# A change to a kernel

A Trainium2 kernel in raw Bass. Each change is traced through the code before it is run; then its result is given, and at the end why.

## The inputs

From the reference program:

~~~python
kernel_name = 'mk_hybrid_d1_jaxref_r8_52f1ac'
~~~

The reference program's inputs, by name, type and shape:

~~~text
L0_attn_a_x: float32 [1, 2048, 256]
L0_attn_a_Wq: float32 [256, 256]
L0_attn_a_bq: float32 [256]
L0_attn_a_Wk: float32 [64, 256]
L0_attn_a_bk: float32 [64]
L0_attn_a_Wv: float32 [64, 256]
L0_attn_a_bv: float32 [64]
L0_attn_a_Wo: float32 [256, 256]
L0_attn_a_bo: float32 [256]
L0_attn_b_Wq: float32 [256, 256]
L0_attn_b_Wk: float32 [256, 256]
L0_attn_b_Wv: float32 [256, 256]
L0_attn_b_Wo: float32 [256, 256]
L0_ffn_gate_W_packed: int32 [2048, 128]
L0_ffn_gate_scales: float32 [2048, 8]
L0_ffn_up_W_packed: int32 [2048, 128]
L0_ffn_up_scales: float32 [2048, 8]
L0_ffn_down_W_packed: int32 [256, 1024]
L0_ffn_down_scales: float32 [256, 64]
~~~

## The kernel

This version passes the check below. Parts that the changes do not touch are left out, as marked.

~~~python
from contextlib import ExitStack
import numpy as np
import concourse.bass as bass
from concourse import mybir
F32 = mybir.dt.float32
F32R = mybir.dt.float32r
I32 = mybir.dt.int32
BF16 = mybir.dt.bfloat16
ALU = mybir.AluOpType
ACT = mybir.ActivationFunctionType
AX = mybir.AxisListType
P = 128
S = 2048
D = 256
NB = S // P
KC = D // P
TW = 512
NT = S // TW
BT = TW // P
HD = 16
NHEAD = 16
GH = 4
NG = NHEAD // GH
QROWS = 3 * HD
HALF = 64
MAXROW = HALF - 1
MASKED = -1.0e30
F = 2048
# ... lines 29 to 32 left out
VC = 32
WCH = 6 * P
class Tools:
    phases = 0
    whole = None
# ... lines 38 to 40 left out
        self.at = Tools.phases
    def sb(self, name, shape, dt=F32):
        return self.ctx.enter_context(self.nc.sbuf_tensor(f"{name}_{self.at}", shape, dt))
    def ps(self, name, shape, dt=F32):
        return self.ctx.enter_context(self.nc.psum_tensor(f"{name}_{self.at}", shape, dt))
    def sem(self, name):
        return Tools.whole.enter_context(self.nc.semaphore(f"{name}_{self.at}"))
ONE = 1
def start_from_one(eng, sems):
    for sem in sems:
        eng.sem_inc(sem, ONE)
def hold(eng, per, sem, value):
    eng.wait_ge(sem, ONE + value)
# ... lines 54 to 59 left out
class Carve:
    def __init__(self, plain, rounded):
        self.regions, self.at = {False: plain, True: rounded}, {False: 0, True: 0}
    def take(self, shape, dt=F32):
        n, kind = 1, dt == F32R
        for d in shape:
            n *= d
        part = self.regions[kind][:, self.at[kind]:self.at[kind] + n]
        self.at[kind] += n
        if dt == I32:
            part = part.bitcast(dt)
        names = "abcd"[:len(shape)]
        sizes = {k: d for k, d in zip(names, shape)}
        return part if len(shape) == 1 else part.rearrange(f"p ({' '.join(names)}) -> p {' '.join(names)}", **sizes)
class Dequant:
    def __init__(self, t, carve, io, per):
        self.io, self.per = io, per
# ... lines 77 to 80 left out
        self.wv, self.wt = (carve.take((2 * NI,)) for _ in range(2))
        self.st = [carve.take((2, WCH), F32R) for _ in range(2)]
        self.s_ld = [t.sem(f"s_dq_ld{i}") for i in range(2)]
        self.s_st = [t.sem(f"s_dq_st{i}") for i in range(2)]
        self.s_x, self.s_c, self.s_wv, self.s_hl = (t.sem(n) for n in ("s_dq_x", "s_dq_c", "s_dq_wv", "s_dq_hl"))
# ... lines 86 to 102 left out
    def transpose(self, pe, j, part, out):
        pe.wait_ge(self.s_wv, j + 1)
        for c in range(3):
            at = (3 * part + c) * P
            last = pe.transpose(out[:, c * P:(c + 1) * P], self.wv[:, at:at + P], self.per["ident"][:, :])
        return last
# ... lines 109 to 111 left out
    def values(self, pool, s_f, count):
        flat = lambda x: x[:, :, :].rearrange("p n k -> p (n k)")
        r1, r2, mf, sf = self.r1[:, :], self.r2[:, :], self.mf[:, :], self.sf[:, :]
        CH = 8
        for j in range(NF):
            n, b = j, j % 2
            done = [0]
            def step(op):
                op.then_inc(self.s_c, 1)
                done[0] += 1
                pool.wait_ge(self.s_c, n * CH + done[0])
            pool.wait_ge(self.s_x, n + 1)
            if n + 2 < NF:
                self.load(pool, n + 2)
            pool.tensor_copy(mf, flat(self.mg)).then_inc(self.s_c, 1)
            done[0] += 1
            pool.tensor_scalar(r1, flat(self.mg), 4.0, -16.0, ALU.max, ALU.add).then_inc(self.s_c, 1)
            done[0] += 1
            pool.tensor_scalar(r2, flat(self.mg), 6.0, 2.0, ALU.max, ALU.mult).then_inc(self.s_c, 1)
            done[0] += 1
            step(pool.tensor_scalar(sf, flat(self.sg), -1.0, 0.5, ALU.mult, ALU.add))
            step(pool.tensor_tensor(r1, r1, r2, ALU.add))
            step(pool.tensor_tensor(mf, mf, r1, ALU.add))
            step(pool.tensor_tensor(mf, mf, sf, ALU.mult))
            sc = self.per["scales"][:, bass.ds(n, 1), :].rearrange("p o s -> p (o s)")
            pool.tensor_tensor(self.wv[:, :].rearrange("p (s n) -> p s n", n=BLK),
                               self.mf[:, :].rearrange("p (s n) -> p s n", n=BLK),
                               sc.unsqueeze(2).to_broadcast([P, 24, BLK]), ALU.mult).then_inc(self.s_wv, 1)
            pool.wait_ge(s_f, count(j))
            if j >= 2:
                pool.wait_ge(self.s_st[b], 16 * (j // 2))
            pool.tensor_copy(self.st[b][:, 0, :], self.wt[:, :]).then_inc(self.s_c, 1)
            pool.wait_ge(self.s_c, (n + 1) * CH)
            pool.tensor_tensor(self.st[b][:, 1, :], self.wt[:, :], self.st[b][:, 0, :].bitcast(F32),
                               ALU.subtract).then_inc(self.s_hl, 1)
            pool.wait_ge(self.s_hl, n + 1)
            pool.dma_start(self.per["w_scr"][bass.ds(n, 1), :, :].rearrange("o p n -> p (o n)"),
                           self.st[b][:, :, :].bitcast(F32).rearrange("p a n -> p (a n)")).then_inc(self.s_st[b], 16)
        for b in range(2):
            pool.wait_ge(self.s_st[b], 16 * NF // 2)
class NormT:
    def __init__(self, nc, t, per, slots):
        self.nc, self.per, self.slots = nc, per, slots
# ... lines 155 to 159 left out
        self.s_c, self.s_xn, self.s_t, self.s_h, self.s_l = (t.sem(n) for n in ("ln_c", "ln_xn", "ln_t", "ln_h", "ln_l"))
    def stats(self, dve, tile):
        x, st, mv = self.per["x"], self.st, self.mv
        blocks = range(tile * BT, (tile + 1) * BT)
        done = tile * 14
        def chained(op, k):
            op.then_inc(self.s_c, 1)
            dve.wait_ge(self.s_c, done + k)
# ... lines 168 to 173 left out
    def scales(self, dve, tile):
        mv, done = self.mv, tile * 14
        def chained(op, k):
            op.then_inc(self.s_c, 1)
            dve.wait_ge(self.s_c, done + k)
# ... lines 179 to 187 left out
    def norm(self, dve, tile):
        for b in range(BT):
# ... lines 190 to 192 left out
            dve.tensor_scalar(self.xn[:, b, :], self.per["x"][:, blk, :], self.mv[:, blk, 0:1],
                              self.sm[:, 1, blk:blk + 1], ALU.subtract, ALU.mult).then_inc(self.s_xn, 1)
    def turn(self, pe, blk):
# ... lines 196 to 199 left out
        for k in range(KC):
            op = pe.transpose(self.slots[blk % n][:, k, :], self.xn[:, blk % BT, k * P:(k + 1) * P], self.per["ident"][:, :])
        op.then_inc(self.s_t, 1)
    def part(self, hl, blk):
        return self.xnt[:, hl, :, blk * P:(blk + 1) * P]
    def high(self, act, blk):
        act.wait_ge(self.s_t, blk + 1)
        act.activation(self.part(0, blk), self.slots[blk % len(self.slots)][:, :, :], ACT.Copy).then_inc(self.s_h, 1)
    def low(self, dve, blk):
        dve.wait_ge(self.s_h, blk + 1)
        dve.tensor_tensor(self.part(1, blk), self.slots[blk % len(self.slots)][:, :, :], self.part(0, blk).bitcast(F32),
                          ALU.subtract).then_inc(self.s_l, 1)
    def wait_tile(self, eng, tile):
        eng.wait_ge(self.s_l, (tile + 1) * BT)
    def parts(self, k, cols):
        return self.xnt[:, 0, k, cols], self.xnt[:, 1, k, cols]
SLACK = 14
LEAD = 24
# ... lines 218 to 225 stand in the diff
    order = [(g, t) for g in range(NG) for t in (range(NT) if g % 2 == 0 else range(NT - 1, -1, -1))]
    pairs = [("M", g, t, qb, p, c) for g, t in order for qb in range(BT) for p in range(2) for c in range(t + 1)]
    first, ends, total = [], [], 0
    for g, t in order:
        first.append(total)
        total += BT * GH * (t + 1)
        ends.append(total)
    def ahead(s):
        tail = len(order) - NT
        if s < first[1]:
            return min(ends[1], LEAD + (ends[1] - LEAD) * s // (first[1] - 6))
        for k in range(1, len(order) - 1):
            if first[k] <= s < first[k + 1] and (k < NT - 1 or k >= tail):
# ... lines 239 to 241 left out
    plan, made, rows, turns = [], 0, [], []
    def after(x):
        if x[3:6] == (BT - 1, 1, x[2]):
            rows.append([("R", x[1], x[2]), 2 if x[1:3] == (0, 0) else 4])
    def pass_rows():
        for r in list(rows):
            r[1] -= 1
            if r[1] < 0:
                plan.append(r[0])
                rows.remove(r)
    def both_halves():
        x = pairs[made // 2]
        plan.extend([x + (0,), x + (1,)])
        after(x)
        pass_rows()
        return made + 2
    def pass_turns():
        for o in turns:
            o[1] -= 1
    def opening(t, counts, beside=(), after_turn=()):
        nonlocal made
        laid = relayout(t - 1, extra) if t else []
        items = projection(t, extra)
        for k, y in enumerate(items):
# ... lines 266 to 292 stand in the diff
        for kb in range(BT * (t + 1)):
            chunk, place = divmod(step - 13, 9)
            if extra and 0 <= chunk < NF and place == 0:
                plan.append(("X", chunk))
            k = step % (BT * NT * (NT + 1) // 2) - (3 if g else 8)
            if g + 1 < NG and 0 <= k < LOADS:
                plan.append(("LD", g + 1, k))
            if step in turned:
                due.append(turned[step])
            done = late.pop(0) if len(late) == LATE else None
# ... lines 303 to 310 stand in the diff
                        turns.append([("O",) + done[:2], 3])
                while rows and rows[0][0][1:] == (g, t):
                    pass_rows()
                due += later.get(s, [])
                if made % 2 == 0:
                    plan += due + [o for o, n in turns if n < 0]
                    due, turns = [], [o for o in turns if o[1] >= 0]
                plan.append(("S", g, t, kb, h))
                if made < ahead(s) or made % 2:
                    x = pairs[made // 2]
                    plan.append(x + (1 - h % 2,))
                    made += 1
                    if made % 2 == 0:
                        after(x)
                s += 1
                pass_rows()
                while made % 2 == 0 and made + 1 < ahead(s) - 1:
                    if g == 0:
                        plan.append(("FM", 2))
                    made = both_halves()
            if extra and chunk >= 0 and place == 8:
                plan.extend([("T", chunk, 0), ("T", chunk, 1)])
# ... lines 333 to 341 stand in the diff
        self.per, self.layer = per, layer
        self.shared = layer == "a"
        self.NKP = 1 if self.shared else 2
        self.VW = VC if self.shared else GH * VC
        self.qt = [c.take((2, S), F32R) for c in carves]
        self.kt = [c.take((self.NKP, S), F32R) for c in carves]
        self.vg = [c.take((NB, self.VW)) for c in carves]
        self.s_clr = t_.sem("s_clear")
        self.n_clear = 2
# ... lines 351 to 354 left out
    def load(self, sp, g, k, sem):
        u, HI, LO = g % 2, 0, 1
        if k < LOADS - 1:
            h, j, key = k // 6, k // 2 % 3, k % 2 == 1
            to = slice(HALF * h + j * HD, HALF * h + (j + 1) * HD)
            scr = self.per["k_scr" if key else "q_scr"][((HI, LO, HI) if key else (LO, HI, HI))[j], :, :]
            scr = scr.rearrange("(p e r) s -> e r p s", p=2, r=HD)
            src = scr[g, :, 0:1, :] if key and self.shared else scr[2 * g + h, :, :, :]
# ... lines 363 to 366 left out
        sp.dma_start(dst, src).then_inc(sem, 16)
class TileNorm:
    def __init__(self, t, per):
        self.per = per
# ... lines 371 to 374 left out
        self.s_c, self.s_xn, self.s_nb = t.sem("ln_c"), t.sem("ln_xn"), t.sem("ln_bias")
# ... lines 376 to 389 left out
    def scales(self, dve, tile, end):
        c = slice(tile * BT, end * BT)
        ve, y, r = (self.sm[:, k, c] for k in range(3))
        self.chained(dve, dve.tensor_scalar(ve, self.mv[:, c, 1], EPS, None, ALU.add))
        self.chained(dve, dve.tensor_scalar(r.bitcast(I32), ve.bitcast(I32), 1, None, ALU.logical_shift_right))
        self.chained(dve, dve.tensor_scalar(y.bitcast(I32), r.bitcast(I32), -1.0, float(0x5F375A00), ALU.mult, ALU.add))
        for k in range(3):
            self.chained(dve, dve.tensor_tensor(r, ve, y, ALU.mult))
            self.chained(dve, dve.scalar_tensor_tensor(out=r, in0=r, scalar=-0.5, in1=y, op0=ALU.mult, op1=ALU.mult))
            self.chained(dve, dve.scalar_tensor_tensor(out=y, in0=r, scalar=1.5, in1=y, op0=ALU.add, op1=ALU.mult))
# ... lines 400 to 402 left out
        act.activation(out, self.per["x"][:, blk, :], ACT.Identity, bias=self.nb[:, blk:blk + 1],
                       scale=self.sm[:, 1, blk:blk + 1]).then_inc(self.s_xn, 1)
def attention_block(nc, io, per, layer):
    rope = layer == "a"
    extra = rope
    with ExitStack() as ctx:
        t_ = Tools(nc, ctx)
        NPR = 4
# ... lines 411 to 417 stand in the diff
        early, late = Carve(*region), Carve(*region)
        heads = Heads(t_, [Carve(*unit), late], per, layer)
        shared, NKP = heads.shared, heads.NKP
        dq = Dequant(t_, late, io, per) if extra else None
        praw = t_.sb("probs", [P, NPR * GH * TW])
        probs = Carve(praw, None)
        pr = [probs.take((GH, TW)) for _ in range(NPR)]
        nat = Carve(praw, None).take((3, D))
        nat_late = t_.sb("nat_late", [P, 4, D]) if rope else None
        xnt = [early.take((2, KC, TW), F32R) for _ in range(2)]
        xn = early.take((BT, D))
        NST = 3 if rope else 2
        width_st = TW if rope else 2 * TW
        hi, lo = ([early.take((width_st,), F32R) for _ in range(NST)] for _ in range(2))
        sel = early.take((4, P), F32R)
        vst = [early.take((BT, NV, VC)) for _ in range(2)]
        if rope:
            cos, sin = early.take((S,)), early.take((S,))
# ... lines 436 to 441 stand in the diff
        ot = t_.sb("o_t", [P, TW])
        pad = t_.sb("key_pad", [P, 1])
        rc = [t_.sb(f"recip{i}", [P, BT * GH]) for i in range(2)]
        ln = TileNorm(t_, per)
        ring = [t_.ps(f"ring{i}", [P, 2, TW]) for i in range(2)]
        ps_s = [t_.ps(f"ps_s{i}", [P, TW]) for i in range(NSB)]
        ps_o = t_.ps("ps_o", [P, TW])
        qt, kt, vg = ([x[g % 2] for g in range(NG)] for x in (heads.qt, heads.kt, heads.vg))
        q_scr, k_scr, v_scr = per["q_scr"], per["k_scr"], per["v_scr_" + layer]
        x, wt = per["x"], per["wt_" + layer]
        s_ld = t_.sem("s_group_in")
        s_sel, s_pad = t_.sem("s_select"), t_.sem("s_key_pad")
        s_rf, s_rd, s_neg, s_s, s_e, s_pv, s_ot, s_rc = (t_.sem(n) for n in (
            "s_ring_full", "s_ring_done", "s_neg", "s_scores", "s_exp", "s_pv", "s_ot", "s_recip"))
        s_row = [t_.sem(f"s_max_row{u}") for u in range(2)]
        s_h, s_hi, s_vz, s_v0 = (t_.sem(n) for n in ("s_high", "s_part_hi", "s_v_zero", "s_v_first"))
        s_out = [t_.sem(f"s_part_out{i}") for i in range(NST)]
        s_vd = [t_.sem(f"s_v_out{i}") for i in range(2)]
        if rope:
            s_m, s_id, s_wrot, s_add, s_lo = (t_.sem(n) for n in ("s_memset", "s_ident", "s_w_rot", "s_rope_sum", "s_part_lo"))
            s_wl = [t_.sem(f"s_w_in{i}") for i in range(2)]
# ... lines 463 to 468 stand in the diff
        def places(steps):
            return {y: n for n, y in enumerate(steps)}
        def second(y):
            return y[0] == "M" and (y[:6] in seen or seen.add(y[:6]))
        scored_kinds = ("S", "R", "T", "RL")
        seen = set()
# ... lines 475 to 481 stand in the diff
        def part_no(y):
            return y[1] * NF_T + y[2]
        half = [slice(HALF * h, HALF * (h + 1)) for h in range(2)]
        plain = [slice(HALF * h, HALF * h + MAXROW) for h in range(2)]
        shifted = half
        ident, above, below = per["half_ident"], per["above"], per["below"]
        w_groups = [(0, 3, 0), (3, 2, 3), (5, 4, 0), (9, 4, 4)]
        w_landed = [16 * 4, 16 * 2, 16 * 6, 16 * 10]
        def weights(g, part):
            first, n, at = w_groups[g]
            w = per["wt_a"] if first < 5 else per["wt_b"]
            return w[:, part, :, at * P:(at + n) * P].rearrange("p k (c n) -> p c k n", c=n)
        def weights_turned(g, slot):
            n = w_groups[g][1]
            return slot[:, :, :].rearrange("p a n -> p (a n)")[:, 0:n * D].rearrange("p (c k n) -> p c k n", c=n, k=KC)
        def tile_turned(slot):
            return slot[:, :, :].rearrange("p a n -> p (a n)").rearrange("p (b k n) -> p b k n", b=BT, k=KC)
        def tile_part(t, part):
            return xnt[t % 2][:, part, :, :].rearrange("p k (b n) -> p b k n", b=BT)
        def feats(f):
            return (f * P, 64 if f == 2 else P)
        def v_block(slot, b):
            return slot[:, :, :].rearrange("p a n -> p (a n)")[:, b * VN:(b + 1) * VN]
        block = ctx.enter_context(nc.Block())
        def width(t, kb):
            return P * max(0, kb - BT * t)
# ... lines 508 to 528 left out
        def _(sp):
            if rope:
# ... lines 531 to 534 left out
                whole = pairs("a_wq") + [None] + halves("a_wo") + pairs("b_wq") + pairs("b_wk") + halves("b_wv") + halves("b_wo")
                xv = io["x"].rearrange("o (b p) d -> p (o b) d", p=P)
                for c in range(2):
                    sp.dma_start(nat[:, c, :], whole[c]).then_inc(s_wl[0], 16)
# ... lines 539 to 551 left out
            def scratch(t, f):
# ... lines 553 to 555 left out
                sp.wait_ge(s_lo if rope else s_rd, n + 1 if rope else ringed[("PJ", t, f)] + 1)
                scr = k_scr if f == NF_T - 1 else q_scr
                for a, part in enumerate((hi, lo)):
                    if rope:
                        skip, count = (HD, 64) if f == 2 else (2 * HD, P)
# ... lines 561 to 566 left out
            for y in plan:
                if y[0] == "PJ":
                    scratch(y[1], y[2])
                elif y[0] == "VJ":
                    t = y[1]
                    sp.wait_ge(s_rd, ringed[y] + 1)
                    sp.dma_start(v_scr[t * BT:(t + 1) * BT, :, heads.VW:].rearrange("b p n -> p b n"),
                                 vst[t % 2][:, :, heads.VW // VC:, :].rearrange("p b h d -> p b (h d)")).then_inc(s_vd[t % 2], 16)
                elif y[0] == "WL":
                    g = y[1]
                    if g > 1:
                        sp.wait_ge(s_rf, ringed[("W", g - 1)] + 1)
                    at, n, _ = w_groups[g]
                    for c in range(n):
                        sp.dma_start(nat_late[:, c, :], whole[at + c]).then_inc(s_wl[1], 16)
                elif y[0] == "LD":
                    _, g, k = y
                    if k == 0 and g == 1:
                        sp.wait_ge(heads.s_clr, heads.n_clear)
                        for t in range(NT):
                            written(sp, t)
                    elif k == 0:
                        gone = order[(g - 1) * NT - 1]
                        sp.wait_ge(s_pv, pvs[("PV",) + gone + (BT * (gone[1] + 1) - 1,)] + 1)
# ... lines 591 to 601 left out
        def _(pe):
            def slot(y):
                n = ringed[y[:6]]
                if n >= 2:
                    pe.wait_ge(s_rd, n - 1)
# ... lines 607 to 614 left out
            def columns(w, k, at, n):
                return w[:, 0, k, at:at + n], w[:, 1, k, at:at + n]
# ... lines 617 to 621 left out
            for y in plan:
# ... lines 623 to 626 left out
                elif y[0] == "W":
# ... lines 628 to 635 left out
                    for c in range(n):
                        for k in range(KC):
                            op = pe.transpose(dst[:, c, k, :], (nat_late if g else nat)[:, c, k * P:(k + 1) * P], per["ident"][:, :])
                    op.then_inc(s_rf, 1)
                elif y[0] == "TU":
                    t = y[1]
                    out = tile_turned(slot(y))
                    for b in range(BT):
                        pe.wait_ge(ln.s_xn, t * BT + b + 1)
                        for k in range(KC):
                            op = pe.transpose(out[:, b, k, :], xn[:, b, k * P:(k + 1) * P], per["ident"][:, :])
                    op.then_inc(s_rf, 1)
                elif y[0] == "PJ":
                    _, t, f = y
                    if f == 0:
                        pe.wait_ge(s_rd, ringed[("TU", t)] + 1)
# ... lines 652 to 657 stand in the diff
                        for k in range(KC):
                            op = split3(pe, out[0:count, a, :], columns(w, k, at, count), parts(t, k), k == 0, k == KC - 1)
# ... lines 660 to 671 stand in the diff
                    n = part_no(("PJ", t, f))
                    b = n % NST
                    if n == 0:
                        pe.wait_ge(s_sel, 5)
                    pe.wait_ge(s_lo if rope else s_rd, n + 1 if rope else ringed[("PJ", t, f)] + 1)
                    out = bank(y)
                    cols = slice(a * TW, (a + 1) * TW)
                    key = f == NF_T - 1
                    pe.matmul(out[:, :], sel[0:2 * HD, 3 if key else 0, :], lo[b][0:2 * HD, cols], start=True, stop=False)
                    pe.matmul(out[:, :], sel[0:2 * HD, 2 if key else 1, :], hi[b][0:2 * HD, cols],
                              start=False, stop=True).then_inc(s_s, 1)
                elif y[0] == "M":
                    _, g, t, qb, p, c, h = y
                    if (qb, p, c) == (0, 0, 0):
                        if g:
# ... lines 687 to 693 stand in the diff
                    w = TW if c < t else (qb + 1) * P
                    q0 = t * TW + qb * P
                    op = pe.matmul(out[:, h, 0:w], qt[g][plain[h], p, q0:q0 + P],
                                   kt[g][plain[h], p % NKP, c * TW:c * TW + w], start=True, stop=c < t)
                    if c == t:
                        for a in range(2):
                            op = pe.matmul(out[:, h, w - P:w], ident[half[h], a, :], above[half[h], a, :],
                                           start=False, stop=a == 1)
                    if y in ends:
                        op.then_inc(s_rf, 1)
                elif y[0] == "R":
# ... lines 705 to 707 left out
                    for b in range(BT):
                        last = pe.transpose(out[0:GH, b * P:(b + 1) * P], neg[rank[g, t] % 2][:, b, :], per["ident"][:, :])
                    last.then_inc(s_s, 1)
                elif y[0] == "T":
                    dq.transpose(pe, y[1], y[2], bank(y)).then_inc(s_s, 1)
                elif y[0] == "S":
                    _, g, t, kb, h = y
                    out = bank(y)
                    if kb == 0 and h == 0:
# ... lines 717 to 719 left out
                    w0 = width(t, kb)
                    diagonal = kb >= BT * t
                    op = pe.matmul(out[:, 0:TW - w0], kt[g][shifted[h % 2], (h // 2) % NKP, kb * P:(kb + 1) * P],
                                   qt[g][shifted[h % 2], h // 2, t * TW + w0:(t + 1) * TW],
                                   start=True, stop=not diagonal)
                    if diagonal:
                        for a in range(2):
                            op = pe.matmul(out[:, 0:P], ident[half[h % 2], a, :], below[half[h % 2], a, :],
                                           start=False, stop=a == 1)
                    op.then_inc(s_s, 1)
                elif y[0] == "PV":
                    _, g, t, kb, part = y
# ... lines 732 to 743 stand in the diff
                    _, g, t = y
                    pe.wait_ge(s_ot, rank[g, t] + 1)
                    out = slot(y)
                    for b in range(BT):
                        last = pe.transpose(out[:, 0, b * P:(b + 1) * P], ot[:, b * P:(b + 1) * P], per["ident"][:, :])
                    last.then_inc(s_rf, 1)
        @block.scalar
        def _(act):
            if rope:
# ... lines 753 to 755 left out
            def rotated():
                act.wait_ge(s_rd, ringed[("W", 0)] + 1)
                for hl in range(2):
                    for k in range(KC):
                        for n, src, dst in ((D, 0, 0), (64, D, D)):
                            w = wt[:, hl, k, src:src + n].bitcast(F32).rearrange("p (i j) -> p i j", j=2)
                            r = wrot[:, hl, k, dst:dst + n].rearrange("p (i j) -> p i j", j=2)
                            act.activation(r[:, :, 0], w[:, :, 1], ACT.Copy, scale=-1.0)
                            op = act.activation(r[:, :, 1], w[:, :, 0], ACT.Copy)
                op.then_inc(s_wrot, 1)
            for y in plan:
                if y[0] == "W":
                    act.wait_ge(s_rf, ringed[y] + 1)
                    act.activation(weights(y[1], 0), weights_turned(y[1], ring[ringed[y] % 2]), ACT.Copy).then_inc(s_h, 1)
                elif y[0] == "N":
                    t = y[1]
                    act.wait_ge(ln.s_nb, scaled[t])
                    if t:
                        act.wait_ge(s_rf, ringed[("TU", t - 1)] + 1)
                    for b in range(BT):
                        ln.norm(act, xn[:, b, :], t * BT + b)
                elif y[0] == "TU":
                    act.wait_ge(s_rf, ringed[y] + 1)
                    act.activation(tile_part(y[1], 0), tile_turned(ring[ringed[y] % 2]), ACT.Copy).then_inc(s_h, 1)
                    if rope and y[1] == 0:
                        rotated()
                elif y[0] == "PJ":
                    n = part_no(y)
                    b = n % NST
                    if n >= NST:
# ... lines 786 to 791 stand in the diff
                        act.wait_ge(s_rf, ringed[y] + 1)
                        act.activation(hi[b], ring[ringed[y] % 2][:, :, :].rearrange("p a n -> p (a n)"), ACT.Copy).then_inc(s_hi, 1)
                if y[0] in scored_kinds:
                    act.wait_ge(s_s, scored[y] + 1)
                    src = ps_s[scored[y] % NSB]
                if y[0] == "R":
                    k = rows[y]
                    if k >= 2:
                        act.wait_ge(s_row[k % 2], 32 * (k // 2))
                    act.activation(row[k % 2][:, :], src[0:GH, :], ACT.Copy).then_inc(s_e, 1)
                elif y[0] == "T":
                    dq.fetch(act, y[1], y[2], src).then_inc(s_e, 1)
                elif y[0] == "RL":
                    _, t, f, a = y
                    cols = slice(t * TW, (t + 1) * TW)
                    if f < NF_T - 1:
                        dst = heads.qt[0][:, f if rope else a, cols]
                        act.activation(dst, src[:, :], ACT.Copy).then_inc(s_e, 1)
                    else:
                        if (t, a) == (0, 0):
                            act.wait_ge(s_pad, 1)
                        act.activation(heads.kt[0][:, a, cols], src[:, :], ACT.Identity, bias=pad[:, 0:1]).then_inc(s_e, 1)
                elif y[0] == "S":
                    _, g, t, kb, h = y
                    n = pvs[("PV", g, t, kb)]
                    w0 = width(t, kb)
# ... lines 818 to 824 stand in the diff
                        before = ("O",) + order[k - 1]
                        act.wait_ge(s_rf, ringed[before] + 1)
                    act.activation(ot[:, :], ps_o[:, :], ACT.Copy).then_inc(s_ot, 1)
        @block.gpsimd
        def _(pool):
            def masks():
                whole = per["ident"]
                pool.memset(whole[:, :], 0.0).then_inc(s_m, 1)
                pool.wait_ge(s_m, 1)
                pool.affine_select(out=whole[:, :], in_=whole[:, :], compare_op=ALU.not_equal, fill=1.0,
# ... lines 835 to 837 left out
                pool.memset(ident[:, :, :], 0.0).then_inc(s_m, 1)
# ... lines 839 to 858 left out
            def selections():
                picks = ((0, slice(0, 1), False), (1, slice(1, 3), False), (2, slice(0, 3, 2), True), (3, slice(1, 2), True))
                pool.memset(sel[:, :, :].bitcast(F32), 0.0).then_inc(s_sel, 1)
                pool.wait_ge(s_sel, 1)
                for i, js, key in picks:
                    dst = sel[0:2 * HD, i, :].rearrange("p (h j d) -> p h j d", h=2, d=HD)[:, :, js, :]
                    n = len(range(4)[js])
                    if key and shared:
                        src = per["ident"][0:2 * HD, 0:HD].unsqueeze(1).unsqueeze(1).to_broadcast([2 * HD, 2, n, HD])
                    else:
                        src = per["ident"][0:2 * HD, 0:2 * HD].rearrange("p (h d) -> p h d", h=2).unsqueeze(2).to_broadcast([2 * HD, 2, n, HD])
                    pool.tensor_copy(dst, src).then_inc(s_sel, 1)
                pool.tensor_tensor(pad[:, :], per["ident"][:, MAXROW:MAXROW + 1], per["ident"][:, P - 1:P], ALU.add).then_inc(s_pad, 1)
            if rope:
                masks()
            selections()
            for i in range(2):
                pool.memset(vst[i][:, :, :, HD:HD + 1], 1.0).then_inc(s_vz, 1)
# ... lines 877 to 896 stand in the diff
            written(pool, NT - 1)
            pool.wait_ge(s_e, laid_out(NT - 1))
            pool.wait_ge(s_v0, NT)
            heads.clear(pool, 1)
            if extra:
                for j in range(2):
                    dq.load(pool, j)
                dq.values(pool, s_e, lambda j: scored[("T", j, 1)] + 1)
        @block.vector
        def _(dve):
            def chunk_max(y, n):
                _, g, t, qb, p, c = y
                w = TW if c < t else (qb + 1) * P
                dve.tensor_reduce(mp[rank[y[1:3]] % 2][:, qb, 2 * p:2 * p + 2, c], ring[n % 2][:, :, 0:w], AX.X, ALU.max).then_inc(s_rd, 1)
# ... lines 911 to 915 left out
            def normalize(g, t, n):
# ... lines 917 to 920 left out
                dst = per["att"][:, t * BT:(t + 1) * BT, g * GH * HD:(g + 1) * GH * HD]
                dve.tensor_tensor(dst.rearrange("p b (h d) -> p b h d", h=GH), o[:, :, :, 0:HD],
                                  rc[k % 2][:, :].rearrange("p (q h) -> p q h", q=BT).unsqueeze(3).to_broadcast([P, BT, GH, HD]),
                                  ALU.mult).then_inc(s_rd, 1)
            def signed_bias():
                dve.wait_ge(s_bias, 16 * 13)
                for r, c in ((P, slice(0, 2)), (64, slice(2, 3))):
# ... lines 928 to 930 left out
            def rope_parts(y):
                _, t, f = y
                n, count = part_no(y), feats(f)[1]
                cols = slice(t * TW, (t + 1) * TW)
                src = ring[ringed[y] % 2]
                if n == 0:
                    signed_bias()
                    dve.wait_ge(s_rope, 16 * 2)
                if n >= 2:
                    dve.wait_ge(s_lo, n - 1)
# ... lines 941 to 946 stand in the diff
                n = ringed.get(y[:6])
                if y[0] == "LS":
                    if rope:
                        dve.wait_ge(s_x[y[1]], 16)
                    ln.stats(dve, y[1])
                elif y[0] == "LC":
                    ln.scales(dve, *y[1:])
                elif y[0] == "W":
                    dve.wait_ge(s_h, turned[y] + 1)
                    dve.tensor_tensor(weights(y[1], 1), weights_turned(y[1], ring[n % 2]), weights(y[1], 0).bitcast(F32),
                                      ALU.subtract).then_inc(s_rd, 1)
                elif y[0] == "TU":
                    dve.wait_ge(s_h, turned[y] + 1)
                    dve.tensor_tensor(tile_part(y[1], 1), tile_turned(ring[n % 2]), tile_part(y[1], 0).bitcast(F32),
                                      ALU.subtract).then_inc(s_rd, 1)
                elif y[0] == "PJ" and rope:
                    rope_parts(y)
                elif y[0] == "PJ":
                    b = part_no(y) % NST
                    dve.wait_ge(s_hi, part_no(y) + 1)
                    dve.tensor_tensor(lo[b], ring[n % 2][:, :, :].rearrange("p a n -> p (a n)"), hi[b].bitcast(F32),
                                      ALU.subtract).then_inc(s_rd, 1)
                elif y[0] == "VJ":
                    t = y[1]
                    dve.wait_ge(s_rf, n + 1)
                    if t == 0:
                        dve.wait_ge(s_vz, 4)
                    if t >= 2:
                        dve.wait_ge(s_vd[t % 2], 16 * (t // 2))
                        dve.wait_ge(s_v0, t - 1)
                    src = ring[n % 2][:, :, :].rearrange("p a n -> p (a n)")[:, 0:BT * VN].rearrange("p (b h d) -> p b h d", b=BT, d=HD)
                    dst = vst[t % 2][:, :, :, 0:HD]
                    if rope:
                        dve.tensor_tensor(dst, src, bv.rearrange("p (h d) -> p h d", d=HD).unsqueeze(1).to_broadcast([P, BT, NV, HD]),
                                          ALU.add).then_inc(s_rd, 1)
                    else:
                        dve.tensor_copy(dst, src).then_inc(s_rd, 1)
                elif y[0] == "X":
                    dq.unpack(dve, y[1])
                elif y[0] == "M" and y in ends:
                    dve.wait_ge(s_rf, n + 1)
                    chunk_max(y[:6], n)
                    if y[3:6] == (BT - 1, 1, y[2]):
                        dve.wait_ge(s_rd, n + 1)
                        tile_max(y[1], y[2])
                elif y[0] == "O":
                    dve.wait_ge(s_rf, n + 1)
                    normalize(y[1], y[2], n)
def output_phase(nc, io, per, layer):
    wo = 3 * P if layer == "a" else 6 * P
    with ExitStack() as ctx:
# ... lines 998 to 1000 left out
        at = [t.sb(f"att_t{i}", [P, 2, KC, P], F32R) for i in range(2)]
        s_t, s_h, s_l, s_o, s_x, s_b = (t.sem(n) for n in ("s_t", "s_h", "s_l", "s_o", "s_x", "s_b"))
        att, x, wt = per["att"], per["x"], per["wt_" + layer]
# ... lines 1004 to 1025 left out
        def _(act):
            for b in range(NB):
# ... lines 1028 to 1030 left out
                act.activation(at[b % 2][:, 0, :, :], ps[b % 2][:, :, :], ACT.Copy).then_inc(s_h, 1)
        def add(dve, b):
# ... lines 1033 to 1035 left out
            dve.tensor_tensor(x[:, b, :], x[:, b, :], po[b % 2][:, :], ALU.add).then_inc(s_x, 1)
        @block.vector
        def _(dve):
            for b in range(NB):
                dve.wait_ge(s_h, b + 1)
                dve.tensor_tensor(at[b % 2][:, 1, :, :], ps[b % 2][:, :, :], at[b % 2][:, 0, :, :].bitcast(F32),
                                  ALU.subtract).then_inc(s_l, 1)
# ... lines 1043 to 1046 left out
        def _(pool):
            for b in range(NB if layer == "a" else 0):
                pool.tensor_tensor(x[:, b, :], x[:, b, :], per["bo"][:, :], ALU.add).then_inc(s_b, 1)
def mlp_phase(nc, io, per, store):
    LAG = 2
    with ExitStack() as ctx:
# ... lines 1053 to 1065 left out
        s_gu, s_sq, s_arg, s_th, s_gl, s_i, s_ih, s_il, s_d, s_dx, s_out = (t.sem(n) for n in (
# ... lines 1067 to 1071 left out
        def _(sp):
            for n in range(NF):
                sp.dma_start(w[:, n, :, :].bitcast(F32).rearrange("p a n -> p (a n)"), per["w_scr"][n, :, :]).then_inc(s_w[n], 16)
            if store:
# ... lines 1076 to 1079 left out
                sp.wait_ge(s_out, 16 * NT)
        @block.tensor
        def _(pe):
# ... lines 1083 to 1117 left out
            ln.wait_tile(pe, NT - 1)
# ... lines 1119 to 1123 left out
        def _(act):
# ... lines 1125 to 1127 left out
            def tile(i):
# ... lines 1129 to 1134 left out
                def third(i, n):
# ... lines 1136 to 1138 left out
                    act.activation(ih[n % NI][:, :], ti[n % 2][:, :], ACT.Copy).then_inc(s_ih, 1)
# ... lines 1140 to 1154 left out
        def _(dve):
# ... lines 1156 to 1161 left out
            def add(i):
                dve.wait_ge(s_d, ONE + i * NF + NF)
                x = per["x"][:, bass.ds(i * BT, BT), :]
                dve.tensor_tensor(x, x, ps_d[:, :, :], ALU.add).then_inc(s_dx, 1)
            def tile(i):
                beside = isinstance(i, int)
                for n in range(NF):
# ... lines 1169 to 1172 left out
                    dve.scalar_tensor_tensor(out=ta[b][:, :], in0=ta[b][:, :], scalar=1.0, in1=ps_g[b][:, :],
                                             op0=ALU.add, op1=ALU.mult).then_inc(s_arg, 1)
# ... lines 1175 to 1177 left out
                    dve.scalar_tensor_tensor(out=tb[b][:, :], in0=tb[b][:, :], scalar=1.0, in1=ps_g[b][:, :],
                                             op0=ALU.add, op1=ALU.mult).then_inc(s_gl, 1)
# ... lines 1180 to 1191 left out
        def _(pool):
            start_from_one(pool, [s_il])
            with pool.Fori(0, NT) as i:
                for n in range(NF):
                    pool.wait_ge(s_ih, ONE + i * NF + (n + 1))
                    pool.tensor_tensor(il[n % NI][:, :], ti[n % 2][:, :], ih[n % NI][:, :].bitcast(F32),
                                       ALU.subtract).then_inc(s_il, 1)
# ... lines 1199 to 1203 left out
def build(nc, io):
    Tools.phases = 0
    with ExitStack() as ctx:
        Tools.whole = ctx
        t = Tools(nc, ctx)
        per = {
            "x": t.sb("x", [P, NB, D]),
            "wt_b": t.sb("w_t_b", [P, 2, KC, 8 * P], F32R),
            "ident": t.sb("ident", [P, P]),
# ... lines 1213 to 1220 left out
            "held": t.sem("s_held"), "s_w": [t.sem(f"s_w{n}") for n in range(NF)],
# ... lines 1222 to 1255 left out
~~~

## The check

Each version is built for the chip and then run in the instruction-level simulator with its race detector on. The run must end, and the outputs must be finite and agree with the reference within bounds. A version can fail by a data race, a semaphore race, a deadlock, NaN or inf, wrong values, a read of memory that it has not written, or a refusal by the build. The simulator fills memory that was never written with NaN and refuses most reads of bytes that still belong to an earlier tile. The race detector takes semaphore waits and drains, with what follows from them, as order. Queue order serves between TensorE's matmuls and transposes, except in the row-tile case below; on another engine it does not order a compute instruction's write after an earlier compute instruction's read, whatever the distance. It also counts as data races, when nothing orders them, two engines on one PSUM bank and 32-partition quadrant, reads included; two matmuls from different row tiles of one tiling mode into one bank and quadrant; and two Pool instructions in which different Q7 cores both read or both write the same 16 partitions, the cores being counted from each operand's start partition. A wait on an engine's compute instruction covers its earlier compute instructions. Most reads of SBUF or PSUM bytes last written under another tensor's name are refused, padding included.

## Change 1, to the kernel above

~~~diff
--- before.py
+++ after.py
@@ -218,8 +218,11 @@
 LOADS = 13
 WARM = {(0, 0): 8, (0, 1): 24}
 LATE = 2
+WHOLE = 2
 def projection(t, shared):
-    return [("PJ", t, f) for f in range(3 if shared else 2)] + [("VJ", t)]
+    return [("PJ", t, f) for f in range(3)] if shared else [("PJ", t, 0), ("PJ", t, 1), ("VJ", t)]
+def values(t, shared):
+    return [("VJ", t)] if shared else []
 def relayout(t, shared):
     return [[("RL", t, f, 0)] for f in range(3)] if shared else [[("RL", t, f, a) for a in range(2)] for f in range(2)]
 def attention_plan(extra):
@@ -266,27 +269,24 @@
             plan.extend(laid[k] if k < len(laid) else [])
             plan.append(y)
             if k == 0:
+                plan.extend(values(t - 1, extra) if t else [])
                 plan.extend(beside)
-            if k == len(items) - 3:
+            if k == (1 if extra else 0):
                 plan.extend([("TU", t + 1), ("F", 6), *after_turn])
             for _ in range(counts[k - len(items)] if counts else 0):
                 made = both_halves()
                 plan.append(("F", 4))
-    plan += [("LS", 0), ("LC", 0, 1), ("N", 0), ("LS", 1)]
-    if extra:
-        plan += [("LS", 2), ("W", 0), ("LS", 3), ("TU", 0), ("F", 12), ("LC", 1, 4), ("N", 1)]
-        opening(0, [], [], [("N", 2)])
-    else:
-        plan += [("F", 40), ("TU", 0), ("F", 12), ("LC", 1, 2), ("N", 1)]
-        opening(0, [], [("LS", 2)], [("LS", 3), ("LC", 2, 4), ("N", 2)])
-    opening(1, [0, 0, 2, 2], [], [("N", 3)])
-    opening(2, [2, 2, 2, 2] if extra else [2, 3, 3])
+    plan += [("LS", 0), ("LC", 0, 1), ("N", 0), ("LS", 1)] + ([("W", 0)] if extra else [("F", 40)])
+    plan += [("TU", 0), ("F", 12), ("LC", 1, 2), ("N", 1)]
+    opening(0, [], [("LS", 2)], [("LS", 3), ("LC", 2, 4), ("N", 2)])
+    opening(1, [0, 2, 2] if extra else [0, 2, 2], [], [("N", 3)])
+    opening(2, [2, 3, 3])
     later = {}
     laid, items = relayout(NT - 2, extra), projection(NT - 1, extra)
     for k, y in enumerate(items):
-        later[k * BT * GH // len(items)] = (laid[k] if k < len(laid) else []) + [y]
+        later[k * BT * GH // len(items)] = (laid[k] if k < len(laid) else []) + [y] + (values(NT - 2, extra) if k == 0 else [])
     for k, x in enumerate(relayout(NT - 1, extra)):
-        later[BT * GH + 2 + 4 * k] = x
+        later[BT * GH + 2 + 4 * k] = x + (values(NT - 1, extra) if k == 0 else [])
     turned = {30: ("WL", 1), 36: ("W", 1), 42: ("WL", 2), 50: ("W", 2), 56: ("WL", 3), 64: ("W", 3)} if extra else {}
     late, due, s, step = [], [], 0, 0
     for g, t in order:
@@ -303,8 +303,9 @@
             for h in range(GH):
                 if done and h % 2 == 0:
                     at = done[2] - BT * done[1]
-                    if at < 2 or h == (0 if at == BT - 1 else 2):
-                        plan.append(("PV",) + done + (1 if at >= 2 else h // 2,))
+                    whole = at >= 2 or done[0] == 0 and done[1] < NT - 1
+                    if not whole or h == (0 if at == BT - 1 else 2):
+                        plan.append(("PV",) + done + (WHOLE if whole else h // 2,))
                     if h:
                         pass_turns()
                     if h == 0 and at == BT - 1:
@@ -333,9 +334,7 @@
             late.append((g, t, kb))
             step += 1
     for done in late:
-        for half in range(2):
-            if half or done[2] - BT * done[1] < 2:
-                plan.append(("PV",) + done + (half,))
+        plan.append(("PV",) + done + (WHOLE,))
     return order, plan + [o for o, _ in turns] + [("O",) + order[-1]]
 class Heads:
     def __init__(self, t_, carves, per, layer):
@@ -411,7 +410,7 @@
         NSB = 3
         NV = NG if rope else NHEAD
         VN = NV * HD
-        u_plain, r_plain = NB * (VC if rope else GH * VC), 8272 if rope else 5120
+        u_plain, r_plain = NB * (VC if rope else GH * VC), 8784 if rope else 5120
         u_round, r_round = 2 * S + (S if rope else 2 * S), 9216 if rope else 8704
         unit = [t_.sb("unit_plain", [P, u_plain]), t_.sb("unit_rounded", [P, u_round], F32R)]
         region = [t_.sb("region_plain", [P, r_plain]), t_.sb("region_rounded", [P, r_round], F32R)]
@@ -436,6 +435,7 @@
             bias, sign, bv = early.take((3, 2)), early.take((1,)), early.take((64,))
             wrot = early.take((2, KC, D + 64), F32R)
             ra, rb = ([early.take((TW,)) for _ in range(2)] for _ in range(2))
+            vt = early.take((TW,))
         mp = [t_.sb(f"chunk_max{i}", [P, BT, GH, NT]) for i in range(2)]
         neg = [t_.sb(f"neg_max{i}", [P, BT, GH]) for i in range(2)]
         row = [t_.sb(f"max_row{i}", [GH, TW], F32R) for i in range(2)]
@@ -463,6 +463,7 @@
             s_x = [t_.sem(f"s_x_in{i}") for i in range(NT)]
             s_bias, s_rope, s_later = t_.sem("s_bias_in"), t_.sem("s_rope_in"), t_.sem("s_scales_in")
             s_bs, s_ra = t_.sem("s_bias_sign"), t_.sem("s_rope_a")
+            s_vt = t_.sem("s_v_turned")
         NF_T, N_OUT = 3 if rope else 2, 16 * 2
         order, plan = attention_plan(extra)
         rank = {x: k for k, x in enumerate(order)}
@@ -475,7 +476,7 @@
         ends = places([y for y in plan if second(y)])
         ringed = places(list(dict.fromkeys(y[:6] for y in plan if y[0] in ("M", "O", "W", "TU", "PJ", "VJ"))))
         scored, rows = places([y for y in plan if y[0] in scored_kinds]), places([y for y in plan if y[0] == "R"])
-        pvs = places([y[:4] for y in plan if y[0] == "PV" and y[4] == 1])
+        pvs = places([y[:4] for y in plan if y[0] == "PV" and y[4]])
         scaled = {t: n for n, y in enumerate([y for y in plan if y[0] == "LC"], 1) for t in range(y[1], y[2])}
         turned = places([y for y in plan if y[0] in ("W", "TU")])
         last_v = ringed[("VJ", NT - 1)] + 1
@@ -652,6 +653,8 @@
                     out = slot(y)
                     for a in range(2):
                         at, count = feats(f) if rope else ((2 * f + a) * P, P)
+                        if rope and a == 0:
+                            count = P
                         if rope and (t, f, a) == (0, 0, 1):
                             pe.wait_ge(s_wrot, 1)
                         w = wrot if rope and a else wt
@@ -660,12 +663,15 @@
                     op.then_inc(s_rf, 1)
                 elif y[0] == "VJ":
                     t = y[1]
+                    if rope:
+                        pe.wait_ge(s_vt, t + 1)
                     out = slot(y)
-                    at = 2 * P + 64 if rope else 4 * P
                     for b in range(BT):
-                        for k in range(KC):
+                        if rope:
+                            op = pe.transpose(v_block(out, b), vt[64:P, b * P:(b + 1) * P], per["ident"][64:P, 64:P])
+                        for k in range(0 if rope else KC):
                             op = split3(pe, v_block(out, b), parts(t, k, slice(b * P, (b + 1) * P)),
-                                        columns(wt, k, at, VN), k == 0, k == KC - 1)
+                                        columns(wt, k, 4 * P, VN), k == 0, k == KC - 1)
                     op.then_inc(s_rf, 1)
                 elif y[0] == "RL":
                     _, t, f, a = y
@@ -687,7 +693,6 @@
                             pe.wait_ge(s_ld, heads.n_load * g)
                         else:
                             pe.wait_ge(s_e, laid_out(t))
-                            pe.wait_ge(s_v0, t + 1)
                     out = ring[ringed[y[:6]] % 2] if y in ends else slot(y)
                     warm(beside, out[:, 0, :])
                     beside = 0
@@ -732,12 +737,14 @@
                     pe.wait_ge(s_e, scored[("S", g, t, kb, GH - 1)] + 1)
                     if kb == 0:
                         pe.wait_ge(s_ot, rank[g, t])
-                    c = slice(max(width(t, kb), TW // 2 * part), TW // 2 * (part + 1))
+                        if g == 0:
+                            pe.wait_ge(s_v0, t + 1)
+                    c = slice(max(width(t, kb), TW // 2 if part == 1 else 0), TW if part else TW // 2)
                     n = pvs[y[:4]]
                     for h in range(GH):
                         v = vg[g][:, kb, 0:VC] if shared else vg[g][:, kb, h * VC:(h + 1) * VC]
                         last = pe.matmul(ps_o[32 * h:32 * h + VC, c], v, pr[n % NPR][:, h, c],
-                                         start=kb == 0 and part == 0, stop=kb == BT * (t + 1) - 1)
+                                         start=kb == 0 and part != 1, stop=kb == BT * (t + 1) - 1)
                     if part:
                         last.then_inc(s_pv, 1)
                 elif y[0] == "O":
@@ -786,6 +793,11 @@
                         act.wait_ge(s_out[b], N_OUT * (n // NST))
                     if rope:
                         count = feats(y[2])[1]
+                        if y[2] == 2:
+                            act.wait_ge(s_rf, ringed[y] + 1)
+                            if y[1]:
+                                act.wait_ge(s_rf, ringed[("VJ", y[1] - 1)] + 1)
+                            act.activation(vt[64:P, :], ring[ringed[y] % 2][64:P, 0, :], ACT.Copy).then_inc(s_vt, 1)
                         act.wait_ge(s_add, n + 1)
                         act.activation(hi[b][0:count, :], ra[n % 2][0:count, :], ACT.Copy).then_inc(s_hi, 1)
                     else:
@@ -818,7 +830,7 @@
                     if h == 0 and n >= NPR:
                         act.wait_ge(s_pv, n - NPR + 1)
                     act.activation(pr[n % NPR][:, h, w0:TW], src[:, 0:TW - w0], ACT.Exp, scale=SCALE).then_inc(s_e, 1)
-                elif y[0] == "PV" and y[4] == 1 and y[3] == BT * (y[2] + 1) - 1:
+                elif y[0] == "PV" and y[4] and y[3] == BT * (y[2] + 1) - 1:
                     act.wait_ge(s_pv, pvs[y[:4]] + 1)
                     k = rank[y[1:3]]
                     if k:
@@ -877,20 +889,21 @@
                 pool.memset(vst[i][:, :, :, HD + 1:VC], 0.0).then_inc(s_vz, 1)
             if rope:
                 biases(pool)
-            for t in range(NT):
-                if rope:
-                    for f in range(NF_T):
-                        n = part_no(("PJ", t, f))
-                        count = feats(f)[1]
-                        a, b = ra[n % 2][0:count, :], rb[n % 2][0:count, :]
-                        pool.wait_ge(s_rd, ringed[("PJ", t, f)] + 1)
-                        pool.tensor_tensor(a, a, b, ALU.add).then_inc(s_add, 1)
-                        pool.wait_ge(s_hi, n + 1)
-                        pool.tensor_tensor(lo[n % NST][0:count, :], a, hi[n % NST][0:count, :].bitcast(F32),
-                                           ALU.subtract).then_inc(s_lo, 1)
-                pool.wait_ge(s_rd, ringed[("VJ", t)] + 1)
-                pool.tensor_copy(heads.vg[0][:, t * BT:(t + 1) * BT, :].rearrange("p b (h d) -> p b h d", d=VC),
-                                 vst[t % 2][:, :, 0:heads.VW // VC, :]).then_inc(s_v0, 1)
+            for y in plan:
+                if y[0] == "PJ" and rope:
+                    n = part_no(y)
+                    count = feats(y[2])[1]
+                    a, b = ra[n % 2][0:count, :], rb[n % 2][0:count, :]
+                    pool.wait_ge(s_rd, ringed[y] + 1)
+                    pool.tensor_tensor(a, a, b, ALU.add).then_inc(s_add, 1)
+                    pool.wait_ge(s_hi, n + 1)
+                    pool.tensor_tensor(lo[n % NST][0:count, :], a, hi[n % NST][0:count, :].bitcast(F32),
+                                       ALU.subtract).then_inc(s_lo, 1)
+                elif y[0] == "VJ":
+                    t = y[1]
+                    pool.wait_ge(s_rd, ringed[y] + 1)
+                    pool.tensor_copy(heads.vg[0][:, t * BT:(t + 1) * BT, :].rearrange("p b (h d) -> p b h d", d=VC),
+                                     vst[t % 2][:, :, 0:heads.VW // VC, :]).then_inc(s_v0, 1)
             pool.wait_ge(s_rf, last_v)
             pool.wait_ge(s_rd, last_v)
             written(pool, NT - 2)
@@ -941,6 +954,8 @@
                 dve.wait_ge(s_rf, ringed[y] + 1)
                 dve.scalar_tensor_tensor(out=ra[n % 2][0:count, :], in0=src[0:count, 0, :], scalar=bias[0:count, f, 0:1],
                                          in1=cos[0:count, cols], op0=ALU.add, op1=ALU.mult).then_inc(s_ra, 1)
+                if f == 2:
+                    dve.wait_ge(s_vt, t + 1)
                 dve.scalar_tensor_tensor(out=rb[n % 2][0:count, :], in0=src[0:count, 1, :], scalar=bias[0:count, f, 1:2],
                                          in1=sin[0:count, cols], op0=ALU.add, op1=ALU.mult).then_inc(s_rd, 1)
             for y in plan:
~~~

### Trace

**Step 1. Hunks in order.**
- Constants: `WHOLE = 2`. `projection` gives three `PJ` in layer a, with `VJ` moved to `values`.
- `opening`: `VJ(t-1)` follows `PJ(t,0)`, and `TU` comes at k = 1 (layer a) or k = 0 (layer b). The two preambles become one.
- Counts become `[0, 2, 2] if extra else [0, 2, 2]` for opening 1 and `[2, 3, 3]` for opening 2. `later` is rebuilt.
- `PV` may be one whole instruction. The tail uses `WHOLE`, and `pvs` and the ACT test follow.
- `r_plain` goes from 8272 to 8784, with new `vt` and `s_vt`.
- PE: `PJ` f = 2, a = 0 has 128 rows. `VJ` transposes `vt`. `s_v0` moves from M to PV.
- ACT copies ring rows 64..127 to `vt`. Pool walks the plan. DVE waits for `s_vt`.

**Step 2. Space and extent of `vt`.** The printed early plain carve is xn 1024, vst 2·4·4·32 = 1024, cos and sin 4096, bias/sign/bv 6+1+64 = 71, ra and rb 2048, which sums to 8263. With `vt` 512 it is 8775, within 8784. Growth is 2 KiB per partition; the whole total cannot be formed from the printed lines.

**Step 3. Is the new V path right?** `PJ(t,2)` with a = 0 takes wt columns 256..383: 64 K features, then 64 V features at 320, the old `2 * P + 64`. V transposed thus lands on ring rows 64..127, half 0. For a = 1 `feats` gives 64 again, since `count` is recomputed in the loop. The transpose takes `vt[64:P, 128 columns]` with `ident[64:P, 64:P]`, a true identity, and gives [128, 64] in `v_block`. Both operands are fp32 and start at partition 64. The values and shape agree with what DVE's `VJ` reads.

**Step 4. Can ACT and DVE collide on the ring bank?** ACT reads quadrants 2 and 3 of half 0, while DVE's first op reads `src[0:64, 0, :]`, quadrants 0 and 1. The Trainium skill's PSUM page says different quadrants of one bank may be accessed together. DVE's second op waits `dve.wait_ge(s_vt, t + 1)` before its `s_rd` increment, so the slot is freed only after ACT's read. No conflict.

**Step 5. Reuse of `vt`.** For t > 0 ACT waits for `s_rf` of `VJ(t-1)`, which reads the old `vt`. That VJ comes after `PJ(t,0)` and so before `PJ(t,2)` in PE's order. PE's `VJ` waits `s_vt >= t + 1`. The later clear of unit 1 is behind `pool.wait_ge(s_rf, last_v)`, which covers the last transpose. Closed in both directions.

**Step 6. Pool's new order.** In layer a: PJ(0,0..2), PJ(1,0), VJ(0), PJ(1,1), and so on. DVE at n waits `s_lo >= n - 1`, part n-2, which precedes on Pool. DVE `VJ(2)` waits `s_v0 >= 1`, and `VJ(0)` is earlier. In layer b only `VJ` matches, as before. No cycle here.

**Step 7. `s_v0` and PV.** `PV(0,t,0)` waits `s_v0 >= t + 1`. `VJ(3)` is due by s = 18 in both layers, long before `PV(0,3,0)`. A whole `PV` starts with `start=kb == 0 and part != 1`, so its start covers all 512 columns at kb = 0. The column slice for part 2 is max(width, 0)..512, and it increments `s_pv` once. Sound.

**Step 8. Do the pairs in the openings come after what they read?** In layer a, `relayout(0)` is `[RL(0,0,0)], [RL(0,1,0)], [RL(0,2,0)]`, one list per item k. `opening(1)` now has three items, and the count used is `counts[k - 3]`.
- k = 0: RL(0,0), PJ(1,0), VJ(0), count 0.
- k = 1: RL(0,1), PJ(1,1), TU(2), then count 2, so `both_halves` twice.
- k = 2: RL(0,2), PJ(1,2), then count 2.

At k = 1 the first `both_halves` takes `pairs[0]`, which is `M(0,0,0,0,0)`. The old list `[0, 0, 2, 2]` over four items placed it at k = 2, after RL(0,2). It now precedes RL(0,2).

**Step 9. Follow that M on PE.** For (qb, p, c) = (0, 0, 0) and g = 0, PE runs `pe.wait_ge(s_e, laid_out(t))` with t = 0. `s_e` is incremented by ACT once per scored item in plan order. Ahead of this M the scored items are only RL(0,0) and RL(0,1), so `s_e` can reach 2. RL(0,2) is the f = `NF_T - 1` part, the one whose ACT copy writes `heads.kt[0][:, a, cols]`, and this M reads `kt[g]`. Its matmuls stand later in PE's own stream.

`laid_out` is defined in a line left out. The wait guards qt and kt of tile t, and Pool uses the same call before clearing the early region, so it must count all of the tile's RLs: a value of 3. PE then waits for an increment that needs PE's later matmul. ACT is stuck at RL(0,2) on `s_s`, and nothing else raises `s_e`.

**Step 10. Second place.** After opening 1, `made` is 4 pairs. Opening 2 `[2, 3, 3]` gives 6 at k = 0 and 9 at k = 1. Pair index 8 is `M(0,1,0,0,0)`, and RL(1,2) is laid only at k = 2. The same cycle would recur there. Layer b has two RL lists, complete at k = 1, so its `[0, 2, 2]` is sound.

**Step 11. Remaining places.** In the merged preamble, `N(2)` waits for LC(2,4), which DVE reaches after `TU(1)`; ACT does `TU(1)` before `N(2)`. `xnt` loses one reader, and `TU(t+1)` still follows the last reader on PE. These hold.

**Step 12. Weighing.** The V path appears ordered by `s_vt` and `s_rf`. The layer a counts put the first score pair ahead of the key relayout it waits for, in PE's own order and on every schedule. Were the hidden `laid_out` weaker, the same M would read unwritten `kt`, but a hang is far likelier. The forecast is a deadlock in the first attention block.

Verdict before the run: it deadlocks (chance of passing: 4 in 100).

### Result

The version deadlocked.

~~~text
DeadlockException: Deadlock detected!
simulate(): machine quiescent with 19 timeline(s) still parked — deadlock:
  core 0 I-423: parked on SemWait { wait: SyncWait { sync_type: semaphore, id: 136, ant_name: Some("s_exp_4"), wait_mode: sem_ge_imm, wait_value: Some(3), wait_reg: None }, receive_overhead_ns: 12 }
  core 0 I-5874: parked on SemWait { wait: SyncWait { sync_type: semaphore, id: 135, ant_name: Some("s_scores_4"), wait_mode: sem_ge_imm, wait_value: Some(3), wait_reg: None }, receive_overhead_ns: 4 }
  core 0 I-7664: parked on SemWait { wait: SyncWait { sync_type: semaphore, id: 133, ant_name: Some("s_ring_done_4"), wait_mode: sem_ge_imm, wait_value: Some(13), wait_reg: None }, receive_overhead_ns: 35 }
[cut]
~~~

## Trying a fix

Steps 9 and 10 found it: `s_exp_4` at 3 is PE's first M, `s_scores_4` at 3 is ACT's RL(0,2), and `s_ring_done_4` at 13 is Pool's PJ(1,2), ring item 12. The repair needs both openings' early counts moved to k = 2; the message is cut.

~~~diff
--- before.py
+++ after.py
@@ -280,6 +280,6 @@
     plan += [("TU", 0), ("F", 12), ("LC", 1, 2), ("N", 1)]
     opening(0, [], [("LS", 2)], [("LS", 3), ("LC", 2, 4), ("N", 2)])
-    opening(1, [0, 2, 2] if extra else [0, 2, 2], [], [("N", 3)])
-    opening(2, [2, 3, 3])
+    opening(1, [0, 0, 4] if extra else [0, 2, 2], [], [("N", 3)])
+    opening(2, [2, 2, 4] if extra else [2, 3, 3])
     later = {}
     laid, items = relayout(NT - 2, extra), projection(NT - 1, extra)
~~~

Layer a now places pairs 0 to 3 after RL(0,2), and pair 8, the first of tile 1, after RL(1,2). Pairs 4 to 7 belong to tile 0. The total stays 12 pairs, or 24 halves, equal to `LEAD`, and layer b is untouched. The remaining risk is a fault that the hang hid, in the new `vt` path or in left-out waits; the printed order of `s_vt`, `s_rf` and `s_v0` holds. Chance of passing: 82 in 100.

The patched version passed the check.

The pass confirms the cycle's cure. No wait is added: the pairs only move in the plan, behind the key relayouts they wait for and the PJ laid with each, so the first opening lays no pair after PJ(1,1). In the second opening, one pair moves; "both openings' early counts moved to k = 2" overstates it, as two of three stay at k = 1. The second opening's line was not tested alone, and the patched version was not run on a chip.

## Why change 1 failed

The rule comes from the code: an in-order queue must not wait for work behind itself. Before the change, layer a's four-item counts laid the first score pair of tile 0 and of tile 1 after that tile's last relayout. A chip would hang too: matmuls stay in program order, per the Trainium skill's TensorE page, and its hang guide lists unsatisfiable semaphore waits.

The trace in hindsight. The forecast was right, by the true cause. Steps 8 and 9 decided it, and both hold. Step 9 inferred `laid_out(0)` as 3 from a left-out line; the printed wait value settles that, and the hang excludes step 12's alternative of reading unwritten `kt`. Step 10's second cycle agrees with the counts but was not run, since the first hang comes earlier, and the value of `laid_out(1)` stays inferred from a left-out line; the patched version lacks it, with 4 + 2 + 2 = 8 pairs before k = 2.

To carry over. When a change moves instructions within an in-order engine's stream, list the new order and check that each wait on that engine needs, directly or through other engines, no instruction standing later in the same stream.
